# Window schedule of the last early recurrence turns, run beside the end of the aggregation loop

A Trainium2 kernel in raw Bass, reviewed for correctness before it was run.

## The reference

~~~python
import numpy as np
import jax
import jax.numpy as jnp
def _softmax(x, axis=-1):
    return jax.nn.softmax(x, axis=axis)
def _gelu(x):
    return jax.nn.gelu(x, approximate=True)
def _silu(x):
    return jax.nn.silu(x)
def _sigmoid(x):
    return jax.nn.sigmoid(x)
def _layernorm(x, axis=-1, eps=1e-05):
    m = jnp.mean(x, axis=axis, keepdims=True)
    v = jnp.var(x, axis=axis, keepdims=True)
    return (x - m) / jnp.sqrt(v + eps)
def _scatter_add(tgt, idx, src, axis=0):
    return tgt.at[idx].add(src)
def _segment_sum(src, seg, n):
    return jax.ops.segment_sum(src, seg, n)
kernel_name = 'mk_gnn_ffn_d1_gnn_r32_88c1e4'
def setup_inputs(seed: int=0):
    np.random.seed(seed)
    _w = jnp.asarray
    def _rec_inputs():
        import jax
        import jax.numpy as jnp
        _gk = jax.random.key(seed)
        x = -0.0002117 + 1 * jax.random.normal(jax.random.fold_in(_gk, 1), (3125, 256), jnp.float32)
        _s = jax.random.randint(jax.random.fold_in(_gk, 2), (25000,), 0, 3125, jnp.int32)
        _d = jax.random.randint(jax.random.fold_in(_gk, 3), (25000,), 0, 3125, jnp.int32)
        _loop = jnp.arange(3125, dtype=jnp.int32)
        src = jnp.concatenate([_s, _d, _loop])
        dst = jnp.concatenate([_d, _s, _loop])
        _o = jnp.argsort(dst, stable=True)
        src = src[_o]
        dst = dst[_o]
        return (x, src, dst)
    x, src, dst = _rec_inputs()
    def _L0_gnn_setup():
        import jax, jax.numpy as jnp
        import numpy as np
        N_NODES = 3125
        N_EDGES = 100000
        IN_CH = 256
        OUT_CH = 256
        key = jax.random.key(seed)
        k1, k2, k3, k4, k5 = jax.random.split(key, 5)
        x = jax.random.normal(k1, (N_NODES, IN_CH), dtype=jnp.float32)
        src = jax.random.randint(k2, (N_EDGES,), 0, N_NODES, dtype=jnp.int64)
        dst = jax.random.randint(k3, (N_EDGES,), 0, N_NODES, dtype=jnp.int64)
        bound = 1.0 / np.sqrt(IN_CH)
        weight = jax.random.uniform(k4, (IN_CH, OUT_CH), minval=-bound, maxval=bound, dtype=jnp.float32)
        bias = jax.random.uniform(k5, (OUT_CH,), minval=-bound, maxval=bound, dtype=jnp.float32)
        return {'x': x, 'src': src, 'dst': dst, 'weight': weight, 'bias': bias}
    _L0_gnn_all = _L0_gnn_setup()
    _L0_gnn_in = {k: v for k, v in _L0_gnn_all.items() if k in ('weight', 'bias')}
    del _L0_gnn_all
    def _L0_ffn_setup():
        import jax, jax.numpy as jnp
        import numpy as np
        from jax import lax
        key = jax.random.key(seed)
        B, T, I, H = (64, 64, 256, 256)
        ks = jax.random.split(key, 13)
        s = 1.0 / np.sqrt(H)
        def w(k, shape):
            return jax.random.uniform(k, shape, jnp.float32, -s, s)
        return {'x': jax.random.normal(ks[0], (B, T, I), jnp.float32), 'U_i': w(ks[1], (I, H)), 'V_i': w(ks[2], (H, H)), 'b_i': w(ks[3], (H,)), 'U_f': w(ks[4], (I, H)), 'V_f': w(ks[5], (H, H)), 'b_f': w(ks[6], (H,)), 'U_c': w(ks[7], (I, H)), 'V_c': w(ks[8], (H, H)), 'b_c': w(ks[9], (H,)), 'U_o': w(ks[10], (I, H)), 'V_o': w(ks[11], (H, H)), 'b_o': w(ks[12], (H,))}
    _L0_ffn_all = _L0_ffn_setup()
    _L0_ffn_in = {k: v for k, v in _L0_ffn_all.items() if k in ('U_i', 'V_i', 'b_i', 'U_f', 'V_f', 'b_f', 'U_c', 'V_c', 'b_c', 'U_o', 'V_o', 'b_o')}
    del _L0_ffn_all
    return {'x': x, 'src': src, 'dst': dst, 'L0_gnn_weight': _L0_gnn_in['weight'], 'L0_gnn_bias': _L0_gnn_in['bias'], 'L0_ffn_U_i': _L0_ffn_in['U_i'], 'L0_ffn_V_i': _L0_ffn_in['V_i'], 'L0_ffn_b_i': _L0_ffn_in['b_i'], 'L0_ffn_U_f': _L0_ffn_in['U_f'], 'L0_ffn_V_f': _L0_ffn_in['V_f'], 'L0_ffn_b_f': _L0_ffn_in['b_f'], 'L0_ffn_U_c': _L0_ffn_in['U_c'], 'L0_ffn_V_c': _L0_ffn_in['V_c'], 'L0_ffn_b_c': _L0_ffn_in['b_c'], 'L0_ffn_U_o': _L0_ffn_in['U_o'], 'L0_ffn_V_o': _L0_ffn_in['V_o'], 'L0_ffn_b_o': _L0_ffn_in['b_o']}
def reference(x, src, dst, L0_gnn_weight, L0_gnn_bias, L0_ffn_U_i, L0_ffn_V_i, L0_ffn_b_i, L0_ffn_U_f, L0_ffn_V_f, L0_ffn_b_f, L0_ffn_U_c, L0_ffn_V_c, L0_ffn_b_c, L0_ffn_U_o, L0_ffn_V_o, L0_ffn_b_o):
    import jax
    import jax.numpy as jnp
    def _L0_gnn_ref(x, src, dst, weight, bias):
        import jax, jax.numpy as jnp
        import numpy as np
        N_NODES = 3125
        N_EDGES = 100000
        IN_CH = 256
        OUT_CH = 256
        h = jnp.matmul(x, weight) + bias
        agg = jax.ops.segment_sum(h[src], dst, num_segments=N_NODES)
        deg = jax.ops.segment_sum(jnp.ones((src.shape[0],), dtype=h.dtype), dst, num_segments=N_NODES)
        deg = jnp.maximum(deg, 1.0)[:, None]
        return agg / deg
    def _L0_ffn_ref(x, U_i, V_i, b_i, U_f, V_f, b_f, U_c, V_c, b_c, U_o, V_o, b_o):
        import jax, jax.numpy as jnp
        import numpy as np
        from jax import lax
        B, T, _ = x.shape
        H = U_i.shape[1]
        xt = jnp.swapaxes(x, 0, 1)
        xi = xt @ U_i + b_i
        xf = xt @ U_f + b_f
        xg = xt @ U_c + b_c
        xo = xt @ U_o + b_o
        h0 = jnp.zeros((B, H), x.dtype)
        c0 = jnp.zeros((B, H), x.dtype)
        def step(carry, xs):
            h, c = carry
            xi_t, xf_t, xg_t, xo_t = xs
            i_t = jax.nn.sigmoid(xi_t + h @ V_i)
            f_t = jax.nn.sigmoid(xf_t + h @ V_f)
            g_t = jnp.tanh(xg_t + h @ V_c)
            o_t = jax.nn.sigmoid(xo_t + h @ V_o)
            c_new = h * c + i_t * g_t
            h_new = o_t * jnp.tanh(c_new)
            return ((h_new, c_new), h_new)
        (_, _), hs = lax.scan(step, (h0, c0), (xi, xf, xg, xo))
        return jnp.swapaxes(hs, 0, 1)
    x = x + _L0_gnn_ref(_layernorm(x, axis=-1), src, dst, L0_gnn_weight, L0_gnn_bias)
    x = x + _L0_ffn_ref(_layernorm(x, axis=-1)[None], L0_ffn_U_i, L0_ffn_V_i, L0_ffn_b_i, L0_ffn_U_f, L0_ffn_V_f, L0_ffn_b_f, L0_ffn_U_c, L0_ffn_V_c, L0_ffn_b_c, L0_ffn_U_o, L0_ffn_V_o, L0_ffn_b_o)[0]
    return x
_drawn_inputs = setup_inputs
def setup_inputs(seed=0):
    import zlib
    import numpy as np
    out = dict(_drawn_inputs(seed))
    spreads = {}
    factors = {'L0_ffn_V_i': 8.0,
     'L0_ffn_b_i': 22.853,
     'L0_ffn_V_c': 3.851,
     'L0_ffn_b_c': 7.032,
     'L0_ffn_V_o': 8.0,
     'L0_ffn_b_o': 8.0}
    for name, (base, spread) in spreads.items():
        noise = np.random.default_rng([zlib.crc32(name.encode()), seed]).standard_normal(out[name].shape)
        drawn = base * np.exp(spread * noise) if base else spread * noise
        out[name] = jnp.asarray(drawn.astype(out[name].dtype))
    for name, factor in factors.items():
        out[name] = (out[name] * factor).astype(out[name].dtype)
    return out
~~~

## The kernel before

This version deadlocked:

~~~text
DeadlockException: Deadlock detected!
simulate(): machine quiescent with 29 timeline(s) still parked — deadlock:
  core 0 I-17966: parked on SemWait { wait: SyncWait { sync_type: semaphore, id: 178, ant_name: Some("e_gate"), wait_mode: sem_ge_imm, wait_value: Some(41), wait_reg: None }, receive_overhead_ns: 7 }
  core 0 I-17968: parked on DeviceAcquire { device: Engine { engine: DVE, component: WAIT_STAGE }, role: OTHER, parts: DeviceParts { mask: 65535, mode: 0 } }
  core 0 I-4211: parked on SemWait { wait: SyncWait { sync_type: semaphore, id: 173, ant_name: Some("gx_ready"), wait_mode: sem_ge_imm, wait_value: Some(66), wait_reg: None }, receive_overhead_ns: 8 }
  core 0 I-4213: parked on DeviceAcquire { device: Engine { engine: Activation, component: WAIT_STAGE }, role: OTHER, parts: DeviceParts { mask: 65535, mode: 0 } }
  core 0 I-4214: parked on DeviceAcquire { device: Engine { engine: Activation, component: WAIT_STAGE }, role: OTHER, parts: DeviceParts { mask: 65535, mode: 0 } }
  core 0 I-4216: parked on DeviceAcquire { device: Engine { engine: Activation, component: WAIT_STAGE }, role: OTHER, parts: DeviceParts { mask: 65535, mode: 0 } }
  core 0 I-4218: parked on DeviceAcquire { device: Engine { engine: Activation, component: WAIT_STAGE }, role: OTHER, parts: DeviceParts { mask: 65535, mode: 0 } }
  core 0 I-4220: parked on DeviceAcquire { device: Engine { engine: Activation, component: WAIT_STAGE }, role: OTHER, parts: DeviceParts { mask: 65535, mode: 0 } }
[cut]
~~~

Parts that the change does not touch are left out, as marked.

~~~python
from contextlib import ExitStack
import concourse.bass as bass
from concourse import mybir
F32 = mybir.dt.float32
I32 = mybir.dt.int32
U32 = mybir.dt.uint32
F16 = mybir.dt.float16
ALU = mybir.AluOpType
ACT = mybir.ActivationFunctionType
AX_X = mybir.AxisListType.X
P = 128
EPS = 1e-5
NODE_BLOCK = 125
RUN = 5
WINDOWS = 125
HOT_WINDOWS = 4
STEPS = 25
FIRST_GROUP = 1
HIDDEN = 25
ROUGH = 28
STATE_TOL = 2.0 ** -18
RSQRT_GUESS = 0x5F3759DF
def kernel_body(nc, x, src, dst, dst_src, w_gnn, b_gnn, U_i, V_i, b_i, U_c, V_c, b_c, U_o, V_o, b_o, out):
    N, D = x.shape
    E = src.shape[0]
    H = U_i.shape[1]
    DH = D // P
    HH = H // P
    CHUNKS = N // STEPS
    NB = NODE_BLOCK
    BLOCKS = N // NB
    GROUPS_S = STEPS // RUN
    EDGE_ROWS = 125
    EDGE_COLS = E // EDGE_ROWS
    WIN_EDGES = P
    NW = GROUPS_S * WINDOWS
    WIN_BATCHES = GROUPS_S
    WIN_ROWS = CHUNKS
    KEYS = RUN * BLOCKS
    GROUPS = -(-NW // HOT_WINDOWS)
    KEYS_WIDE = GROUPS * HOT_WINDOWS
    LINE = 2 * D + 2
    MT = 3 * HH
    G_RUN = 8
    X_CHUNK = 5
    COLS = [(0, (CHUNKS + 1) // 2), ((CHUNKS + 1) // 2, CHUNKS)]
# ... lines 47 to 50 left out
    h_dram = nc.dram_tensor("h_dram", (N, LINE), F16, kind="Internal").ap()
    x1_dram = nc.dram_tensor("x1_dram", (N, D), F32, kind="Internal").ap()
    ORDER_S = [(FIRST_GROUP + g) % GROUPS_S for g in range(GROUPS_S)]
    ORDER = [RUN * s + r for s in ORDER_S for r in range(RUN)]
    with ExitStack() as ctx:
        def sb(name, shape, dt=F32):
            return ctx.enter_context(nc.sbuf_tensor(name, shape, dt))
        def ps(name, shape, dt=F32):
            return ctx.enter_context(nc.psum_tensor(name, shape, dt))
        def sem(name):
            return ctx.enter_context(nc.semaphore(name))
        x_sb = sb("x_sb", [NB, BLOCKS, D])
        COUNTS_AT = 3 * RUN * MT * CHUNKS
        COUNTS_LEN = RUN * BLOCKS * P // 2
# ... lines 65 to 109 left out
        C_START = RUN
# ... lines 111 to 129 left out
        RING = 6
# ... lines 131 to 133 left out
        PART, KEY = 0, 1
# ... lines 135 to 157 left out
        sd = sb("sd", [NB, BLOCKS])
        newton = sb("newton", [NB, BLOCKS])
        shift = sb("shift", [NB, BLOCKS])
        z2 = sb("z2", [NB, 2, D])
        TB = 2
        z2T = sb("z2T", [P, 2, 2, DH, TB, NB], F16)
        n_half = COLS[0][1]
        gate = sb("gate", [P, 2, MT, n_half])
        ig = sb("ig", [P, 2, HH, n_half])
        hc = sb("hc", [P, 2, HH, n_half])
        tc = sb("tc", [P, 2, HH, n_half])
        def whole(t, m):
            return t[:, :, :, :].rearrange("p q m k -> p (q m k)")[:, 0:m * CHUNKS].rearrange("p (m k) -> p m k", m=m)
        gate_w, ig_w, hc_w, tc_w = whole(gate, MT), whole(ig, HH), whole(hc, HH), whole(tc, HH)
        gap = counts_all[:, :, :, :].rearrange("p r t n -> p (r t n)")[:, 0:4 * HH * (CHUNKS - 1)].bitcast(F32).rearrange(
            "p (a m k) -> p a m k", a=2, m=HH)
        near = sb("near", [P, 1])
        far_f = sb("far_f", [1, 1])
        far_i = sb("far_i", [1, 1], I32)
        bank = [ps(f"bank{i}", [P, 512]) for i in range(8)]
        ps_count = [bank[2], bank[3], bank[4]]
        ps_sum = [bank[0], bank[1]]
        ps_zT = bank[5]
        ps_early = bank[7]
        ps_g = [bank[0], bank[1]]
        ps_x = [bank[2], bank[3]]
        ps_out = [bank[4], bank[6], bank[7]]
        ps_one = bank[5]
        EDGES_FIRST = 4
        def edges_at(a, b):
            to, at_col = (bank[2 + a], b) if b < EDGES_FIRST else (bank[7], a)
            return to[:, at_col * WIN_ROWS:(at_col + 1) * WIN_ROWS]
        x_in = [sem(f"x_in{c}") for c in range(BLOCKS // X_CHUNK)]
        dst_rows_in = sem("dst_rows_in")
        w_in = sem("w_in")
        weights_in = sem("weights_in")
        b_in = sem("b_in")
        ident_zero = sem("ident_zero")
        pads_set = sem("pads_set")
        iotas = sem("iotas")
        consts = sem("consts")
        dve_seq = sem("dve_seq")
        before_ready = sem("before_ready")
        before_ps = sem("before_ps")
        rows_known = sem("rows_known")
        win_rows_in = [sem(f"win_rows_in{b}") for b in range(WIN_BATCHES)]
        starts_known = sem("starts_known")
        win_edges_in = [sem(f"win_edges_in{b}") for b in range(WIN_BATCHES)]
        edges_f = sem("edges_f")
        edges_placed = sem("edges_placed")
        edges_ps = sem("edges_ps")
        keys_ready = sem("keys_ready")
        covered_ready = sem("covered_ready")
        covered_ps = sem("covered_ps")
        halved = sem("halved")
        w_max_ready = sem("w_max_ready")
        w_max_all = sem("w_max_all")
        scales_ready = sem("scales_ready")
        unscales_ready = sem("unscales_ready")
        gx_scales_ready = sem("gx_scales_ready")
        w_hi = sem("w_hi")
        w_split = sem("w_split")
        b_split = sem("b_split")
        uv_hi = sem("uv_hi")
        uv_split = sem("uv_split")
        rstd_ready = sem("rstd_ready")
        var_ready = sem("var_ready")
        sqrt_ready = sem("sqrt_ready")
        guess_ready = sem("guess_ready")
        root_seq = sem("root_seq")
        root_ready = sem("root_ready")
        stats_ready = sem("stats_ready")
        newton_seq = sem("newton_seq")
        aggregated = sem("aggregated")
        z_ready = sem("z_ready")
        zT_ps = sem("zT_ps")
        zT_hi = sem("zT_hi")
        zT_ready = sem("zT_ready")
        line_ps = sem("line_ps")
        line_hi = sem("line_hi")
        line_ready = sem("line_ready")
        line_stored = sem("line_stored")
        hot_ready = sem("hot_ready")
        count_ps = sem("count_ps")
        counted = sem("counted")
        sum_ps = sem("sum_ps")
        x1_ready = sem("x1_ready")
        x1_stored = sem("x1_stored")
        z2_ready = sem("z2_ready")
        z2T_ps = sem("z2T_ps")
        z2T_hi = sem("z2T_hi")
        z2T_ready = sem("z2T_ready")
        gx_ps = sem("gx_ps")
        gx_ready = sem("gx_ready")
        bits_early = sem("bits_early")
        e_start = sem("e_start")
        e_seed = sem("e_seed")
        e_ps = sem("e_ps")
        e_gate = sem("e_gate")
        e_hc = sem("e_hc")
        e_ig = sem("e_ig")
        e_c = sem("e_c")
        e_tc = sem("e_tc")
        e_hi = sem("e_hi")
        g_in = sem("g_in")
        g_seq = sem("g_seq")
        g_src_copied = sem("g_src_copied")
        g_rows_ready = sem("g_rows_ready")
        g_rows_in = [[sem(f"g_rows_in{r}_{b}") for b in range(2)] for r in range(-(-BLOCKS // G_RUN))]
        g_hot_ready = sem("g_hot_ready")
        g_used = sem("g_used")
        starts_zero = sem("starts_zero")
        start_ready = sem("start_ready")
        ig_ps = [sem(f"ig_ps{i}") for i in range(2)]
        o_ps = [sem(f"o_ps{i}") for i in range(2)]
        bits_set = sem("bits_set")
        ig_seed = [sem(f"ig_seed{i}") for i in range(2)]
        o_seed = [sem(f"o_seed{i}") for i in range(2)]
        ig_gate = [sem(f"ig_gate{i}") for i in range(2)]
        o_gate = [sem(f"o_gate{i}") for i in range(2)]
        hc_ready = [sem(f"hc_ready{i}") for i in range(2)]
        ig_ready = [sem(f"ig_ready{i}") for i in range(2)]
        c_ready = [sem(f"c_ready{i}") for i in range(2)]
        tc_ready = [sem(f"tc_ready{i}") for i in range(2)]
        h_ready = [sem(f"h_ready{i}") for i in range(2)]
        hi_ready = [sem(f"hi_ready{i}") for i in range(2)]
        lo_ready = [sem(f"lo_ready{i}") for i in range(2)]
        edge_set = sem("edge_set")
        waits_passed = sem("waits_passed")
        near_ready = sem("near_ready")
        near_ps = sem("near_ps")
        far_ready = sem("far_ready")
        x1_back = sem("x1_back")
        hT_ready = sem("hT_ready")
        out_ready = sem("out_ready")
        out_done = sem("out_done")
        out_again = sem("out_again")
        DONE = 3 * STEPS - RUN * FIRST_GROUP
        LAST_ROUND = DONE - STEPS
        POST = DONE - HIDDEN
        def slot_of(t):
            return (t - 1 + RUN * FIRST_GROUP) % STEPS
        def ends_round(t):
            return slot_of(t) == STEPS - 1 and t < DONE
        def c_before(t):
            return C_START if slot_of(t) == 0 else slot_of(t) % RUN
        def c_after(t):
            return C_START if ends_round(t) else (slot_of(t) + 1) % RUN
        def at_gx(t):
            return (t - 1) % STEPS
        def h_before(t):
            return h_start[:, :, :] if slot_of(t) == 0 else h_after(t - 1)
        def h_after(t):
            if ends_round(t):
                return h_start[:, :, :]
            return h_states[:, slot_of(t), :, :]
        def cols_after(t, q):
            c0, c1 = COLS[q]
            return (c0 + 1, min(c1 + 1, CHUNKS)) if ends_round(t) else (c0, c1)
        def h_step(t):
            return h_states[:, bass.ds(t, 1), :, :].rearrange("p t m k -> p (t m) k")
        def out_parts(t, q):
            step = t - LAST_ROUND - (2 if q == 1 else 3)
            parts = [(step, 1 - q)] if step >= 0 else []
            if (t, q) == (DONE, 1):
                parts += [(STEPS - 2, 1), (STEPS - 1, 0), (STEPS - 1, 1)]
            return parts
        OUT_ALL = [(step, d) for step in range(STEPS) for d in range(HH)]
        PRODUCTS = [(0, 0), (1, 0), (0, 1)]
        SUM_AFTER = 4
        FINISH_AT, NORM_AT, TURN_AT, HIGH_AT, LOW_AT = 35, 53, 59, 63, 67
        GATES_AT = 71
        LAST_AT = {FINISH_AT: (583, 605, 630), NORM_AT: (598, 616, 640), TURN_AT: (603, 618, 641),
                   HIGH_AT: (606, 620, 642), LOW_AT: (609, 622, 643)}
        PLACES_END = 670
        def block_at(w, place):
            last = LAST_AT[place]
            if w in last:
                return BLOCKS - len(last) + last.index(w)
            b, rest = divmod(w - place, BLOCKS)
            return b if rest == 0 and 0 <= b < BLOCKS - len(last) else None
        ROUND = 3.0 * 2.0 ** 22
        PAIRS = 11
        BATCHES = [(TB * b, TB * b + TB) for b in range(PAIRS)] + [(b, b + 1) for b in range(TB * PAIRS, BLOCKS)]
        UNITS = MT // 2
        def batch_of(b):
            return (b // TB, b % TB) if b < TB * PAIRS else (b - PAIRS * (TB - 1), 0)
        OUTS = -(-WINDOWS // HOT_WINDOWS)
        def out_group(w):
            g, i = divmod(w, WINDOWS)
            return (g * OUTS + i // HOT_WINDOWS, i % HOT_WINDOWS,
                    i % HOT_WINDOWS == HOT_WINDOWS - 1 or i == WINDOWS - 1)
        LAST_GATES = {PAIRS: (614, 617, 620), PAIRS + 1: (625, 628, 631), PAIRS + 2: (645, 646, 647)}
        LAST_GATES_OUT = {PAIRS: (616, 619, 622), PAIRS + 1: (627, 630, 633), PAIRS + 2: (646, 647, 648)}
        def gates_at(w, out=False):
            last = LAST_GATES_OUT if out else LAST_GATES
            return [(b, (j0, j1), u) for b, (j0, j1) in enumerate(BATCHES) for u in range(UNITS)
                    if w == (last[b][u] if b in last else (j1 - 1) * BLOCKS + GATES_AT + 6 * u + (3 if out else 0))]
        E_SEED, E_PRODUCTS, E_GATE, E_OUT, E_OUT_GATE, E_TANH, E_CELL, E_STATE = 1, 4, 8, 13, 16, 20, 12, 25
        LAST_PARTS = {E_SEED: 0, E_PRODUCTS: 1, E_GATE: 2, E_CELL: 3, E_OUT: 4, E_OUT_GATE: 5, E_TANH: 6, E_STATE: 8}
        LAST_TURNS = {21: 611, 22: 621, 23: 631, 24: 641, 25: 651}
        def early_turn(w, part):
            for t in range(1, HIDDEN + 1):
                if w == (LAST_TURNS[t] + LAST_PARTS[part] if t in LAST_TURNS else (t + 3) * BLOCKS + 13 + part):
                    return t
            return 0
        def early_cols(t):
            n = CHUNKS - 1 if ends_round(t) else CHUNKS
            return slice(0, n), slice(CHUNKS - n, CHUNKS)
        KEYS_FROM, TURN_KEYS, HOTS_FROM = 11, 15, 17
        HOTS_AHEAD = 3
        FIRST_HOTS = OUTS + HOTS_AHEAD
        def first_hots(j):
            return range(max(0, 2 * (j - HOTS_FROM)), max(0, 2 * (j - HOTS_FROM + 1)))
        assert first_hots(BLOCKS + 3).stop <= OUTS - 1
        def gates_bank(unit):
            return bank[4] if unit >= PAIRS * UNITS and unit < len(BATCHES) * UNITS and unit % 2 == 0 else bank[6]
        def tiles_of(eng, one):
            one(0, 0)
            with eng.Fori(0, (EDGE_COLS - 3) // 2) as i:
                one(i * 2 + 1, 1)
                one(i * 2 + 2, 0)
            one(EDGE_COLS - 2, 1)
            one(EDGE_COLS - 1, 0)
        uv_parts = [(n, u, w, w16) for u, (w, w16) in enumerate(((U_sb, U16), (V_sb, V16))) for n in range(3)]
        def where_far(eng, general_blocks, rounds, outputs, first=None):
            eng.wait_ge(far_ready, 1)
            with eng.If(eng.value_load(far_i[0:1, 0:1], min_val=0, max_val=1) > 0):
                if first:
                    first()
                with eng.If(eng.value_load(open_i[0:1, 0:1], min_val=0, max_val=1) > 0):
                    general_blocks()
                if rounds:
                    with eng.Fori(0, CHUNKS) as r:
                        rounds(r * STEPS + POST, r + 1)
                if outputs:
                    outputs()
        block = ctx.enter_context(nc.Block())
        @block.sync
        def _(sp):
            x_steps = x.rearrange("(c t) d -> c t d", t=STEPS)
            x1_steps = x1_dram.rearrange("(c t) d -> c t d", t=STEPS)
            out_steps = out.rearrange("(c t) d -> c t d", t=STEPS)
            sp.dma_start(dst_rows, dst.rearrange("(r c) -> r c", c=EDGE_COLS)).then_inc(dst_rows_in, 16)
            for c in range(0, BLOCKS // X_CHUNK, 2):
                js = slice(c * X_CHUNK, (c + 1) * X_CHUNK)
                sp.dma_start(x_sb[:, js, :], x_steps[:, js, :]).then_inc(x_in[c], 16)
            for n, (U, V, b) in enumerate(((U_i, V_i, b_i), (U_c, V_c, b_c), (U_o, V_o, b_o))):
                sp.dma_start(U_sb[:, :, n, :], U.rearrange("(a p) h -> p a h", p=P)).then_inc(weights_in, 16)
                sp.dma_start(V_sb[:, :, n, :], V.rearrange("(a p) h -> p a h", p=P)).then_inc(weights_in, 16)
                with nc.allow_non_contiguous_dma("bias columns"):
                    sp.dma_start(gb[:, n, :], b.rearrange("(a p) -> p a", p=P)).then_inc(weights_in, 16)
            sp.wait_ge(line_ready, BLOCKS)
            sp.dma_start(h_dram.rearrange("(j p) f -> p j f", p=NB), line).then_inc(line_stored, 16)
            def store_x1(g):
                ts = slice(RUN * ORDER_S[g], RUN * (ORDER_S[g] + 1))
                sp.dma_start(x1_steps[:, ts, :], x_sb[:, ts, :]).then_inc(x1_stored, 16)
            for g in range(GROUPS_S):
                sp.wait_ge(x1_ready, RUN * (g + 1))
                store_x1(g)
            def store_out(t0, t1, done):
                sp.dma_start(out_steps[:, t0:t1, :], x_sb[:, t0:t1, :]).then_inc(done, 16)
            pieces = [(0, 5), (5, 10), (10, 15), (15, 20), (20, 23), (23, 24), (24, 25)]
            for t0, t1 in pieces:
                sp.wait_ge(out_ready, HH * t1)
                store_out(t0, t1, out_done)
            def all_out():
                sp.wait_ge(out_done, 16 * len(pieces))
            def general_blocks():
                sp.dma_start(x_sb[:, :, :], x_steps).then_inc(g_in, 16)
                sp.dma_start(g_dst, dst.rearrange("(r c) -> r c", c=EDGE_COLS)).then_inc(g_in, 16)
                sp.dma_start(g_src, src.rearrange("(r c) -> r c", c=EDGE_COLS)).then_inc(g_in, 16)
                sp.wait_ge(x1_ready, 2 * BLOCKS)
                for g in range(GROUPS_S):
                    store_x1(g)
                sp.wait_ge(x1_stored, 2 * 16 * GROUPS_S)
                sp.wait_ge(gx_ready, MT * (len(BATCHES) + BLOCKS))
            def outputs():
                sp.dma_start(x_sb[:, :, :], x1_steps).then_inc(x1_back, 16)
                for s in range(GROUPS_S):
                    sp.wait_ge(out_ready, HH * (STEPS + RUN * (s + 1)))
                    store_out(RUN * s, RUN * (s + 1), out_again)
                sp.wait_ge(out_again, 16 * GROUPS_S)
            where_far(sp, general_blocks, None, outputs, all_out)
            all_out()
        @block.gpsimd
        def _(pool):
            later = list(range(FIRST_GROUP, GROUPS_S))
            n_later = len(later)
            nc.gpsimd.memset(counts[1][:, :, :, NB:P], 0.0).then_inc(pads_set, 1)
            pool.wait_ge(pads_set, 1)
            nc.gpsimd.iota(row_thr[:, 0:n_later * CHUNKS], pattern=[[RUN, n_later], [STEPS, CHUNKS]],
                           base=RUN * FIRST_GROUP, channel_multiplier=0,
                           allow_small_or_imprecise_dtypes=True).then_inc(iotas, 1)
            nc.gpsimd.iota(row_thr[:, n_later * CHUNKS:NW], pattern=[[RUN, GROUPS_S - n_later], [STEPS, CHUNKS]],
                           base=0, channel_multiplier=0, allow_small_or_imprecise_dtypes=True).then_inc(iotas, 1)
            nc.gpsimd.iota(col_thr[:, 0:n_later], pattern=[[RUN, n_later]], base=RUN * FIRST_GROUP,
                           channel_multiplier=STEPS, allow_small_or_imprecise_dtypes=True).then_inc(iotas, 1)
            nc.gpsimd.iota(col_thr[:, n_later:GROUPS_S], pattern=[[RUN, GROUPS_S - n_later]], base=0,
                           channel_multiplier=STEPS, allow_small_or_imprecise_dtypes=True).then_inc(iotas, 1)
            nc.gpsimd.memset(ones[:, :], 1.0).then_inc(consts, 1)
            nc.gpsimd.memset(ident[:, :], 0.0).then_inc(ident_zero, 1)
            pool.wait_ge(ident_zero, 1)
            nc.gpsimd.affine_select(out=ident[:, :], in_=ident[:, :], compare_op=ALU.not_equal, fill=1.0, base=0,
                                    pattern=[[-1, P]], channel_multiplier=1).then_inc(consts, 1)
            nc.gpsimd.iota(iota[:, :, :], pattern=[[1, P], [0, 2]], base=0, channel_multiplier=0,
                           allow_small_or_imprecise_dtypes=True).then_inc(consts, 1)
            nc.gpsimd.memset(ones16[:, :], 1.0).then_inc(consts, 1)
            nc.gpsimd.memset(kp[:, GROUPS - 1, :, HOT_WINDOWS - kp_last:HOT_WINDOWS], -1.0).then_inc(consts, 1)
            nc.gpsimd.memset(counts[0][:, :, :, NB:P], 0.0).then_inc(consts, 1)
            nc.gpsimd.memset(line[:, :, 2 * D:LINE], 1.0).then_inc(consts, 1)
            def weights_top(n, n0, n1):
                pool.wait_ge(w_max_ready, n)
                nc.gpsimd.partition_all_reduce(w_top[:, n0:n1], w_max[:, n0:n1], P, bass.bass_isa.ReduceOp.max
                                               ).then_inc(w_max_all, 1)
            pool.wait_ge(rows_known, 1)
            for b in range(WIN_BATCHES):
                pool.indirect_dma_start(
                    win_rows[:, b, :], None, dst.rearrange("(r c) -> r c", c=EDGE_COLS),
                    bass.IndirectOffsetOnAxis(ap=row_i[:, b:b + 1].bitcast(U32), axis=0),
                ).then_inc(win_rows_in[b], 16)
                if b == 0:
                    weights_top(1, 0, 1)
            pool.wait_ge(starts_known, 1)
            for b in range(WIN_BATCHES):
                pool.indirect_dma_start(
                    win_edges[:, b, :, :].rearrange("p e a -> p (e a)"), None, dst_src,
                    bass.IndirectOffsetOnAxis(ap=start_i[:, b:b + 1].bitcast(U32), axis=0),
                ).then_inc(win_edges_in[b], 16)
            for in_ in win_edges_in:
                pool.wait_ge(in_, 16)
            nc.gpsimd.tensor_copy(win_edges_f, win_edges.rearrange("p b e a -> p a b e")).then_inc(edges_f, 1)
            weights_seq = [0]
            def halve(w, by):
                nc.gpsimd.tensor_scalar(w, w, by, None, ALU.mult).then_inc(halved, 1)
                weights_seq[0] += 1
            pool.wait_ge(weights_in, 16 * 9)
            for n in (0, 2):
                halve(U_sb[:, :, n, :], 0.5)
                halve(gb[:, n, :], 0.5)
                halve(V_sb[:, :, n, :], 0.25)
            halve(V_sb[:, :, 1, :], 0.5)
            roots = [0]
            def root(turn, j):
                y, t, v = rstd[:, j:j + 1], newton[:, j:j + 1], var_eps[:, j:j + 1]
                def link(ins):
                    roots[0] += 1
                    ins.then_inc(root_seq, 1)
                    pool.wait_ge(root_seq, roots[0])
                pool.wait_ge(guess_ready, turn + 1)
                for three in (3.0, 12.0):
                    link(nc.gpsimd.tensor_scalar(t, y, v, y, ALU.mult, ALU.mult))
                    link(nc.gpsimd.tensor_scalar(y, t, -three, y, ALU.add, ALU.mult))
                link(nc.gpsimd.tensor_scalar(t, y, v, y, ALU.mult, ALU.mult))
                link(nc.gpsimd.tensor_scalar(t, t, -0.5 / 4096.0, 1.5 / 16.0, ALU.mult, ALU.add))
                nc.gpsimd.tensor_tensor(y, y, t, ALU.mult).then_inc(root_ready, 1)
            def early_old_part(t):
                if t == 1:
                    pool.wait_ge(e_start, 2)
                else:
                    pool.wait_ge(e_hi, t - 1)
                nc.gpsimd.tensor_tensor(hc_w, h16[:, 0, :, :], c_st[:, c_before(t), :, :], ALU.mult).then_inc(e_hc, 1)
            weights_top(2, 1, 3)
            for j in range(1, HIDDEN + 4):
                if 1 <= j - 3 <= HIDDEN:
                    early_old_part(j - 3)
                if j - 1 < BLOCKS:
                    root(j - 1, ORDER[j - 1])
            def low_part(q, h, seen):
                c0, c1 = COLS[q]
                pool.wait_ge(h_ready[q], seen)
                pool.wait_ge(hi_ready[q], seen)
                nc.gpsimd.tensor_tensor(h16[:, 1, :, c0:c1], h[:, :, c0:c1], h16[:, 0, :, c0:c1],
                                        ALU.subtract).then_inc(lo_ready[q], 1)
            def old_part(q, h, c):
                c0, c1 = COLS[q]
                nc.gpsimd.tensor_tensor(hc[:, q, :, 0:c1 - c0], h[:, :, c0:c1], c_st[:, c, :, c0:c1], ALU.mult
                                        ).then_inc(hc_ready[q], 1)
            pool.wait_ge(e_hi, HIDDEN)
            for t in range(HIDDEN + 1, DONE + 1):
                n = t - HIDDEN
                if t <= ROUGH:
                    for q in range(2):
                        if n > 1:
                            pool.wait_ge(hi_ready[q], n - 1)
                        old_part(q, h16[:, 0, :, :], c_before(t))
                    if t == ROUGH:
                        pool.sem_inc(lo_ready[0], n)
                        pool.sem_inc(lo_ready[1], n)
                        low_part(0, h_after(t), n)
                    continue
                old_part(0, h_before(t), c_before(t))
                low_part(1, h_before(t), n - 1)
                old_part(1, h_before(t), c_before(t))
                if t < DONE:
                    low_part(0, h_after(t), n)
            def general_block(j):
                if j == 0:
                    pool.wait_ge(line_stored, 16)
                    pool.wait_ge(g_rows_ready, 1)
                def one(e, b):
# ... lines 559 to 1085 left out
        def _(dve):
# ... lines 1087 to 1221 left out
            AHEAD = 8
# ... lines 1223 to 1327 left out
            UV_LOW = {70: 0, 79: 1, 87: 2, 95: 3, 104: 4, 112: 5}
# ... lines 1329 to 1548 left out
_INS = ['x', 'src', 'dst', 'L0_gnn_weight', 'L0_gnn_bias', 'L0_ffn_U_i', 'L0_ffn_V_i', 'L0_ffn_b_i',
        'L0_ffn_U_c', 'L0_ffn_V_c', 'L0_ffn_b_c', 'L0_ffn_U_o', 'L0_ffn_V_o', 'L0_ffn_b_o']
def kernel(**inputs):
# ... lines 1552 to 1557 left out
    for name in _INS:
        a = _np.ascontiguousarray(inputs[name])
        arrays[f"in_{name}_dram"] = a
        args.append(nc.dram_tensor(f"in_{name}_dram", a.shape, _mybir.dt.from_np(a.dtype), kind="ExternalInput").ap())
        if name == "dst":
            a = _np.ascontiguousarray(_np.stack([inputs["dst"], inputs["src"]], axis=1))
            arrays["in_dst_src_dram"] = a
            args.append(nc.dram_tensor("in_dst_src_dram", a.shape, _mybir.dt.from_np(a.dtype),
                                       kind="ExternalInput").ap())
    args.append(nc.dram_tensor("out_0_dram", inputs["x"].shape, _mybir.dt.float32, kind="ExternalOutput").ap())
# ... lines 1568 to 1571 left out
~~~

## The change

The kernel threads 25 early LSTM-like turns through the windows of the graph aggregation, so that the recurrence starts while later node blocks are still being summed. The last turns follow a hand-written table, because their gate inputs arrive close to the end of the aggregation. The previous version stopped with ScalarE waiting on `gx_ready` and VectorE waiting on `e_gate`. This version starts turn 21 one window later, so that its gate inputs are written before it asks for them.

~~~diff
--- before.py
+++ after.py
@@ -354,9 +354,9 @@
             return [(b, (j0, j1), u) for b, (j0, j1) in enumerate(BATCHES) for u in range(UNITS)
                     if w == (last[b][u] if b in last else (j1 - 1) * BLOCKS + GATES_AT + 6 * u + (3 if out else 0))]
         E_SEED, E_PRODUCTS, E_GATE, E_OUT, E_OUT_GATE, E_TANH, E_CELL, E_STATE = 1, 4, 8, 13, 16, 20, 12, 25
         LAST_PARTS = {E_SEED: 0, E_PRODUCTS: 1, E_GATE: 2, E_CELL: 3, E_OUT: 4, E_OUT_GATE: 5, E_TANH: 6, E_STATE: 8}
-        LAST_TURNS = {21: 611, 22: 621, 23: 631, 24: 641, 25: 651}
+        LAST_TURNS = {21: 612, 22: 621, 23: 631, 24: 641, 25: 651}
         def early_turn(w, part):
             for t in range(1, HIDDEN + 1):
                 if w == (LAST_TURNS[t] + LAST_PARTS[part] if t in LAST_TURNS else (t + 3) * BLOCKS + 13 + part):
                     return t
~~~

## The check

The check is the build for the chip, then a run in the instruction-level simulator with its race detector on. The run must end, and the outputs must be finite and agree with the reference within bounds. The ways it can end:

A. it passes
B. a data race: two accesses to the same memory (SBUF, PSUM or DRAM) that nothing orders, a PSUM bank conflict among them
C. a semaphore race: a wait that different increments can meet, or an increment or clear that is not ordered with a wait and can change what the wait sees
D. deadlock or hang: instructions wait on each other for ever, whether the build finds the cycle, the simulator stops, or the run times out
E. NaN or inf turns up in an output or on the way
F. wrong values: finite, but they differ from the reference by more than the check allows
G. a read of memory that was never written or still holds another tile's data, or an access out of bounds
H. the build refuses the kernel: no space, an operand or instruction that the hardware rules do not allow, or a check of the builder such as low-precision accumulation
I. the chip stops the program with an error

## The review, before the run

The engine bodies that emit these parts are mostly not shown. The argument rests on the schedule functions, the Pool body and the old deadlock report.

**What deadlocked.** Turn 21 reads gate input `at_gx(21) = 20`, which lies in batch 10, blocks (20, 22). With `MT = 6`, batches 0 to 10 are complete at `gx_ready = 66`, the value on which ScalarE was parked.

Batch 10 is not in `LAST_GATES_OUT`. Its three units come out at `21*25 + 71 + 6u + 3`, which is 599, 605 and 611. The old seed of turn 21 was also at window 611.

VectorE was parked on `e_gate >= 41`, the first gate of turn 21. Its reader is the cell part, at old window 614. The VectorE queue is strict FIFO (the Trainium skill, "PSUM — Partial Sum Buffer"), so VectorE had already passed 611. The missing `gx_ready` increments must therefore come from ScalarE itself, later in window 611 than the seed that waits for them. That is a self-wait, and a seed at 612 comes after it.

**New positions of turn 21.** Seed 612, products 613, gate 614, cell 615, out 616, out gate 617, tanh 618, state 620. The seed of turn 22 is at 621, still after that state.

**The doubtful place: window 613.** Turn 20 is an ordinary turn, and its state falls at `23*25 + 13 + 25 = 613`. The products of turn 21 need that state and now share its window.
- A cycle would need VectorE to wait, before that state, for PE work issued after the products.
- The old report argues against this. PE could not pass the products at 612 without the missing seed, yet VectorE reached the cell part at 614. VectorE thus got through window 613 with PE held at 612 and ScalarE held at 611.
- Holding PE at 613 is weaker. The state also needs `e_tc` of turn 20, which ScalarE gives at 608.

**Rest of the chain.** Gate 614 follows products 613, and cell 615 follows gate 614. Out gate 617 follows out 616, tanh 618 follows cell 615, and state 620 follows tanh 618. Each wait points to an earlier window.

**Pool.** `early_old_part(21)` waits `e_hi >= 20` and stands before `root(23, ...)`. That root feeds the normalisation of block 23 at 616, which is after 613. `root(24, ...)` stands behind `e_hi >= 21`, now at 620, and is needed at 640. Neither closes a cycle.

**Later turns.** Turn 23 seeds at 631 and its inputs end at 622. Turn 24 seeds at 641 against 633, and turn 25 at 651 against 648. Turn 22 uses batch 10 again. None of them has an equality like 611/611.

**PSUM.** `ps_early = bank[7]` was last read for turn 20 by the out gate at 604. The seed that follows at 612 is in the same ScalarE stream. The last gate units alternate between `bank[6]` and `bank[4]`. Unit 33 at 614 needs unit 32 out at 611, and unit 35 at 620 needs unit 33 out at 616. The sharing of `bank[4]` with `ps_count` is not touched by the change, but its guarding waits are not visible.

**Buffers.** The ScalarE gate at 614 writes `gate` after PE products that wait for `e_hi = 20`, so the VectorE read for turn 20 is ordered before it. Pool writes `hc_w` for turn 22 only after `e_hi = 21`, when the cell of turn 21 has read the old value.

**Counts.** `early_turn` still returns each turn once per part. No two turns share a window for one part, and no number of increments changes.

**Numerics and build.** No shape, dtype, operand or arithmetic changes. Inputs, order of turns and number of turns are the same.

The least trusted place is the tail after window 611. The old run never finished it, so another tight place in the same table could still stop the machine or expose an unordered bank use.

Chances: A 77%, B 4%, C 3%, D 10%, E 1%, F 3%, G 1%, H 0.5%, I 0.5%.

Forecast: A.

## The result

The version passed the check. It also gave the right result on a Trainium2 chip.

## Why

**What decides it.** Two versions differ in one table entry. With `21: 611` the run stopped with ScalarE parked on `gx_ready >= 66` and VectorE on `e_gate >= 41`. With `21: 612` the check passed. The start of turn 21 was therefore the cause, and one window was enough.

**Gate inputs of turn 21.** `at_gx(21)` is 20, which belongs to batch 10, blocks (20, 22). `MT` is 6, so batches 0 to 10 give 66, the value in the report. Batch 10 is not in `LAST_GATES_OUT`, so `(j1 - 1) * BLOCKS + GATES_AT + 6 * u + (3 if out else 0)` puts its units out at 599, 605 and 611. The seed sits at `LAST_TURNS[t] + LAST_PARTS[part]` with `E_SEED: 0`, so it moved from 611 to 612.

**Code order in the old window 611.** GpSimd cannot read PSUM, so the gate inputs leave it through ScalarE or VectorE. VectorE was parked on the first gate of turn 21, whose reader lies at old window 614, so it had passed 611. The reading that fits is this: in ScalarE's stream the seed came first, and the instruction that raises `gx_ready` to 66 came after it in the same window. The seed waited for an increment behind itself. At 612 the order is reversed.

**How close the table was.** The rule for ordinary turns seeds at `(t + 3) * BLOCKS + 13 + part`, with part 1. For an odd turn this is three windows after its batch is out: turn 19 seeds at 564 against 561. For turn 21 it would give 614 against 611. The table pulled the turn three windows forward, which used up exactly that margin.

**The state of turn 20.** It falls at 23·25 + 13 + 25 = 613, the same window as the new products of turn 21. A cycle would need VectorE to wait, before that state, for PE work queued behind those products. The pass shows that none does. The old report points the same way, since VectorE got through 613 while the old products at 612 lacked their seed.

**Turn 21 against turn 22.** The state of turn 21 is now at 620. Turn 22 seeds at 621 and has its products at 622. A start at 615 would put the state at 623, behind those products in window order. Whether that would stop the machine was not run.

**Pool.** In its loop `early_old_part(j - 3)` stands before `root(j - 1, ORDER[j - 1])`.
- `root(23, ...)` is behind `pool.wait_ge(e_hi, t - 1)` with value 20, reached at 613. Block 23 is normalised at 616, from `LAST_AT[NORM_AT]`.
- `root(24, ...)` is behind `e_hi >= 21`, now at 620, and block 24 is normalised at 640.
- The old part of turn 22 writes `hc_w` only after `e_hi` reaches 21, so the cell of turn 21 has read the earlier value.

**PSUM.** `ps_early = bank[7]` was last read for turn 20 by the out gate at 604, as far as the table and the names show, before the seed at 612. Unit 32 leaves `bank[6]` at 611, before unit 33 enters it at 614. The race detector found nothing.

**Values.** No operand, arithmetic or number of turns changes, only where turn 21 stands in the streams.

**Not settled.** The lines that emit the seed and raise `gx_ready` are left out, so their order inside window 611 is inferred. The upper limit for this table entry was not run either.

## On a chip

The check counts a PSUM bank conflict among the data races, and none was reported in the simulator run. That run is not a run under the chip's own timing, and PE, ScalarE and VectorE must stay apart on each PSUM bank and quadrant there too; the PSUM page says that colliding accesses there raise an error and can return wrong data. This version also gave the right result on a Trainium2 chip, which supports the schedule but does not show every possible timing.

## The review in hindsight

The forecast was right. The deciding step put both sides of the wait on one scale: batch 10 "come out at `21*25 + 71 + 6u + 3`, which is 599, 605 and 611", against a seed at 611. From the two parked waits it then drew "That is a self-wait, and a seed at 612 comes after it."

It also tested the new coincidence between turns 20 and 21, window 613, against the old report, and it followed the Pool stream, where a later start of turn 21 could have delayed `root(24, ...)`, which stands behind `e_hi >= 21`.

One wording is too strong: "The missing `gx_ready` increments must therefore come from ScalarE itself". That rests on VectorE following the same window order as ScalarE and on the increment coming after the seed inside the window, in lines left out. The pass agrees with this inference but does not display it.

## What to carry to other kernels

When a hand-written table replaces a schedule formula, work out the margin that the formula gave and the margin that each entry leaves between a producer's slot and its consumer's slot. Treat equal slots on one in-order engine as a possible self-wait until the order inside the slot is known. After moving one entry, recheck the neighbours on both sides and every other engine whose stream stands behind the moved signal. The parked waits of a deadlock report show how far each engine got and help to close such questions.
